# A change to a kernel

A Trainium2 kernel in raw Bass. Each change is traced through the code before it is run; then its result is given, and at the end why.

## The kernel

This version passes the check below. Parts that the changes do not touch are left out, as marked.

~~~python
from contextlib import ExitStack
import concourse.bass as bass
from concourse import mybir
ALU = mybir.AluOpType
ACT = mybir.ActivationFunctionType
F32 = mybir.dt.float32
I32 = mybir.dt.int32
BF16 = mybir.dt.bfloat16
F16 = mybir.dt.float16
AX_X = mybir.AxisListType.X
ds = bass.ds
P = 128
D = 64
T = 8
GE = P * T
W = 40
RING = 3
TWO = 2
NP = 125
BLK = 5
CN = NP * BLK
BC = BLK * D
WT = 6
PARTS = 3
DEG = 96
FAR = -20000.0
ROUND = 12582912.0
SLACK = 31.0
WB = 112
# ... lines 30 to 36 stand in the diff
ALONE = 6
def steps(eng, count, unroll, body):
    assert count % unroll == 0
# ... lines 40 to 61 left out
def unrolled(count, stages, at, between):
    for c in range(count + max(lag for lag, _ in stages)):
        if c == at:
# ... lines 65 to 83 left out
def wait_step(eng, sem, g, each=1):
    if not isinstance(g, int) or g >= 0:
        eng.wait_ge(sem, (g + 1) * each)
def wait_count(eng, sem, n):
    if n > 0:
        eng.wait_ge(sem, n)
def build(nc, x, src, dst, edge_attr, edge_weight, w1, b1, w2, b2, u1, c1, u2, c2, out):
    N = x.shape[0]
    E = src.shape[0]
    NB = N // NP
    CHUNKS = NB // BLK
    FULL = E // GE
    GROUPS = FULL + 1
    OVERLAP = FULL * GE - (E - GE)
    HALF = (GROUPS // 2 + 1, GROUPS // 2 - 1)
    BATCHES = GROUPS // 2
    TILES = GROUPS * T
    COLS = 2 * T * WT
    GC = T * WT
    ROW = NB * GC
# ... lines 104 to 106 left out
    WINDOWS = -(-N // W)
    assert GROUPS % 2 == 0 and HALF[0] % 2 == 0 and max(HALF) <= P and KEYS <= 512
    assert N == NB * NP and NB == CHUNKS * BLK and CHUNKS % 2 == 0 and FULL % RING == 0
    per_group = N * GE / E
    SUMMED = [min(GROUPS, -int(-(CN * (c + 1) + SLACK) // per_group) + 1) for c in range(CHUNKS)]
    READY = [SUMMED[c] + 6 for c in range(CHUNKS)]
    QUADS = GROUPS // QUAD
    GAP = 4
    def ready_for(b):
        first = b // 2 * 2 if b // 2 < QUADS else b
        return sum(READY[c] <= 2 * first + 2 for c in range(CHUNKS - 1))
# ... lines 118 to 128 stand in the diff
            waiting.pop(0)
            n = len(LATE_STEP)
            assert not late_of[q] or LATE_STEP[late_of[q][-1]] + 3 <= s
            LATE_FRONT.append(late_of[q][-1] if late_of[q] else None)
            late_of[q].append(n)
# ... lines 134 to 139 stand in the diff
        return ready_for(b) + (len(late_of[b // 2]) if b // 2 < QUADS else 0)
    def direct_upto(b):
        return sum(ready_for(i) > 0 for i in range(b + 1))
    ENDS = QUADS + 1
    def groups_of(q):
        return min(QUAD, GROUPS - QUAD * q)
# ... lines 146 to 149 left out
    FIRST_PIECE = [sum(len(chunks_left(i)) for i in range(q)) for q in range(ENDS + 1)]
# ... lines 151 to 156 left out
    LAST_BATCH = [max(b for b in range(BATCHES) if b == 0 or window(b) < CN * (c + 1)) for c in range(CHUNKS)]
    assert all(window(b) + WB <= N + W for b in range(BATCHES))
    table1 = nc.dram_tensor("table1", (N, D), F32, kind="Internal").ap()
    table2 = nc.dram_tensor("table2", (N, D), F32, kind="Internal").ap()
    adjacency = nc.dram_tensor("adjacency", (GROUPS, P, ROW), F32, kind="Internal").ap()
    partial = nc.dram_tensor("partial", (P, BATCHES * COLS), F32, kind="Internal").ap()
    QCOLS = QUAD * GC
    CW = BLK * GC
    tail = nc.dram_tensor("tail", (ENDS, P, QUAD * CW), F32, kind="Internal").ap()
    assert all(multiplied(b) > 0 for b in range(BATCHES))
    with ExitStack() as ctx:
        def sb(name, shape, dt=F32):
            return ctx.enter_context(nc.sbuf_tensor(name, shape, dt))
        def psum(name, shape):
            return ctx.enter_context(nc.psum_tensor(name, shape, F32))
        def sem(name):
            return ctx.enter_context(nc.semaphore(name))
# ... lines 174 to 183 left out
        nodes = sb("nodes", [P, 2 * N + W])
        hT = nodes[0:D + 1, 0:N]
        acc1 = nodes[0:D + 1, N:]
# ... lines 187 to 193 stand in the diff
        wgt_g = early[:, 0]
        dst_i = early[:, 1].bitcast(I32)
# ... lines 196 to 200 left out
        piece = stage[:, 0:PIECES * 4 * BLK * GC].rearrange("p (s w) -> p s w", s=PIECES)
# ... lines 202 to 207 left out
        base = sb("base", [P, 2])
        least = sb("least", [P, 2])
        lowest = sb("lowest", [P, 2])
        delta = sb("delta", [P, 2])
# ... lines 212 to 217 left out
        t_cols = sb("t_cols", [P, 2, P])
# ... lines 219 to 232 left out
        hot = sb("hot", [P, TWO, T, W])
        h_stage = hot[0:NP, :, :, :].rearrange("p s t w -> p (s t w)").rearrange("p (s f) -> p s f", s=2)
        hot_sum = sb("hot_sum", [P, TWO, W])
# ... lines 236 to 240 left out
        assert 2 * GROUPS * T <= 2 * (QW + PARTS * QW + KW) and PIECES * 4 * BLK * GC <= STAGE * ROW
        def quad(at, n):
            return bld_bf[:, 2 * at:2 * at + 4 * n].rearrange("p (e t) -> p e t", t=4)
        hot_eq = [quad(s * QW, P) for s in range(2)]
        hot_w = [[quad(2 * QW + s * (PARTS * QW + KW) + k * QW, P) for k in range(PARTS)] for s in range(2)]
        hot_key = [bld_bf[:, 2 * at:2 * at + 4 * KEYS].rearrange("p (t c) -> p t c", t=4)
                   for at in (2 * QW + PARTS * QW, 2 * QW + 2 * PARTS * QW + KW)]
        wgt = bld[:, 0:GROUPS * T].rearrange("p (g t) -> p g t", t=T)
        w_left = bld[:, GROUPS * T:2 * GROUPS * T].rearrange("p (g t) -> p g t", t=T)
        s_back = bld[:, 0:SLOTS * 2 * COLS].rearrange("p (s c) -> p s c", s=SLOTS)
# ... lines 251 to 255 left out
        assert STAGE * ROW + 2 * COLS + 2 * QCOLS <= 10 * GE
        s_stage = stage[:, STAGE * ROW:STAGE * ROW + 2 * COLS].rearrange("p (s c) -> p s c", s=2)
# ... lines 258 to 264 stand in the diff
        iota = sb("iota", [P, 2 * WB])
        eps = sb("eps", [P, 1])
        w1a = sb("w1a", [D + 1, D])
        w1b2 = sb("w1b2", [P, P])
        w2b = sb("w2b", [D + 1, D])
# ... lines 270 to 272 left out
        b2_cols = sb("b2_cols", [D, D])
        u1_deg = sb("u1_deg", [DEG + 1, D])
        u1a = u1_deg[0:D + 1, :]
        u1b = sb("u1b", [D, D])
        u2_s = sb("u2_s", [D + 1, D])
        twice = sb("twice", [P, D])
        pair = [psum(f"pair{i}", [P, 2, 512]) for i in range(4)]
        ea_bank = pair[0][:, 0, :]
        q_bank = pair[0][:, 1, :]
        sum_bank = pair[1][:, 0, :]
# ... lines 283 to 288 stand in the diff
        def wide(slot):
            return pair[slot][0:D, :, :].rearrange("f b n -> f (b n)")[:, 0:BLK * P].rearrange(
                "f (b n) -> f b n", n=P)
        def tall(slot):
            return pair[2][0:NP, slot, 0:BC]
# ... lines 294 to 310 left out
        t_range_made = sem("t_range_made")
        t_off_made = sem("t_off_made")
# ... lines 313 to 328 stand in the diff
        key_made = sem("key_made")
        key_masked = sem("key_masked")
        table_turned = sem("table_turned")
        kept_act = sem("kept_act")
# ... lines 333 to 344 stand in the diff
        ln_sq = sem("ln_sq")
        ln_var = sem("ln_var")
# ... lines 347 to 363 left out
        acc_added = sem("acc_added")
# ... lines 365 to 369 left out
        adj_stored = [sem(f"adj_stored{s}") for s in range(STAGE)]
        tail_stored = [sem(f"tail_stored{s}") for s in range(STAGE)]
# ... lines 372 to 374 left out
        late_back = [sem(f"late_back{s}") for s in range(BACK)]
        late_stored = [sem(f"late_stored{s}") for s in range(BACK)]
        late_done = sem("late_done")
        late_kept = sem("late_kept")
# ... lines 379 to 382 left out
        x1_made = sem("x1_made")
# ... lines 384 to 406 left out
        def blocks(dram, c):
            return dram[ds(c * CN, CN), :].rearrange("(b p) f -> p b f", p=NP)
# ... lines 409 to 418 left out
        def first_of(h):
            return h * HALF[0]
# ... lines 421 to 426 left out
        def sums_of(b, n):
            return partial[:, b * COLS:(b + n) * COLS]
        def back_loads(n):
            return sum(LATE_FRONT[i] is not None or ready_for(2 * LATE_QUAD[i]) > 0
                       for i in range(n % BACK, n + 1, BACK))
        def half_of(bank, i):
            return bank[i % 2 * D:(i % 2 + 1) * D, :]
# ... lines 434 to 438 left out
        def load_groups(eng, tile, dram, loaded):
            split = (HALF[0] - 1) * GE
            for h, g0, n, start in ((0, 1, HALF[0] - 1, 0), (1, 0, HALF[1], split)):
                many = n // 16 * 16
                of = dram[start:start + n * GE].rearrange("(g e) -> g e", e=GE)
                eng.dma_start(tile[g0:g0 + many, h, :], of[0:many, :]).then_inc(loaded, 16)
                eng.dma_start(tile[g0 + many:g0 + n, h, :], of[many:n, :]).then_inc(loaded, 16)
# ... lines 446 to 448 left out
        def _(sp):
# ... lines 450 to 463 left out
            def store_adjacency(g):
# ... lines 465 to 470 left out
                at = g % QUAD * CW
# ... lines 472 to 477 left out
            def load_late(n, c, q, fresh):
# ... lines 479 to 481 left out
                wait_count(sp, late_done, n - LATE + 1)
# ... lines 483 to 486 left out
                if front is not None:
                    sp.wait_ge(late_stored[front % BACK], 16 * (front // BACK + 1))
# ... lines 489 to 492 left out
                if front is not None or ready_for(2 * q):
                    if n >= BACK:
                        sp.wait_ge(late_stored[n % BACK], 16 * (n // BACK))
                    sp.dma_start(late_sum[n % BACK], sums_of(2 * q, 2)).then_inc(late_back[n % BACK], 16)
            def store_late(n, q):
                sp.wait_ge(late_kept, n + 1)
                sp.dma_start(sums_of(2 * q, 2), late_sum[n % BACK]).then_inc(late_stored[n % BACK], 16)
            def load_partial(q):
                wait_count(sp, u_kept, q - SLOTS + 1)
                n = len(batches_of(q))
                sp.dma_start(s_back[:, q % SLOTS, 0:n * COLS], sums_of(2 * q, n)).then_inc(s_loaded[q % SLOTS], 16)
            def load_piece(q, n, c):
                slot, many = n % PIECES, groups_of(q)
                wait_count(sp, piece_used, n - PIECES + 1)
                to = piece[:, slot, 0:many * CW]
                if c == CHUNKS - 1:
                    sp.dma_start(to, tail[q, :, 0:many * CW]).then_inc(piece_loaded[slot], 16)
# ... lines 510 to 531 left out
            def fast_end():
                sp.wait_ge(direct_kept, direct_upto(BATCHES - 1))
                for s in range(STAGE):
                    sp.wait_ge(adj_stored[s], 16 * sum(has_body(g) for g in range(s, GROUPS, STAGE)))
                    sp.wait_ge(tail_stored[s], 16 * len(range(s, GROUPS, STAGE)))
                for s in range(2):
                    n = direct_upto(BATCHES - 1)
                    sp.wait_ge(s_stored[s], 16 * sum(i % 2 == s for i in range(1, n + 1)))
                for s in range(BACK):
                    sp.wait_ge(late_stored[s], 16 * len(range(s, len(LATE_STEP), BACK)))
# ... lines 542 to 563 left out
        def _(pool):
            pool.memset(eps[:, :], 1e-5).then_inc(consts_set, 1)
            pool.memset(ones[:, :], 1.0).then_inc(consts_set, 1)
            pool.memset(ident[:, :], 0.0).then_inc(pool_step, 1)
            pool.memset(w1b2[:, :], 0.0).then_inc(pool_step, 1)
            pool.memset(u1_deg[:, :], 0.0).then_inc(pool_step, 1)
# ... lines 570 to 575 left out
            pool.memset(t_stage[:, :, :], 1.0).then_inc(consts_set, 1)
            pool.dma_start(w1a[0:D, :], w1[0:D, :]).then_inc(w1_loaded, 16)
            pool.dma_start(w1a[D:D + 1, :], b1.rearrange("(o f) -> o f", o=1)).then_inc(w1_loaded, 16)
            for to, of in ((w1b2[0:D, 0:D], w1[D:2 * D, :]),
# ... lines 580 to 584 left out
                pool.dma_start(to, of).then_inc(par_loaded, 16)
            for t in (t_base, t_max, t_min):
                pool.memset(t[:, :, :], 0.0).then_inc(consts_set, 1)
            pool.memset(base[:, :], 0.0).then_inc(consts_set, 1)
            pool.iota(least[:, :], [[HALF[0], 2]], base=-1, channel_multiplier=1,
                      allow_small_or_imprecise_dtypes=True).then_inc(consts_set, 1)
            pool.iota(lowest[:, :], [[STEP * HALF[0], 2]], base=-2 * STEP, channel_multiplier=STEP,
                      allow_small_or_imprecise_dtypes=True).then_inc(lowest_set, 1)
            pool.memset(t_cols[:, :, :], FAR).then_inc(consts_set, 1)
            pool.iota(col_off[:, :, :], [[STEP, 2], [0, T], [1, WT]], base=0, channel_multiplier=0,
                      allow_small_or_imprecise_dtypes=True).then_inc(consts_set, 1)
            pool.wait_ge(lowest_set, 1)
            pool.memset(lowest[0:1, 0:1], float(N + W - WB)).then_inc(lowest_set, 1)
            pool.wait_ge(consts_set, 13)
            pool.memset(nodes[D:DEG + 1, 0:N], 0.0).then_inc(pool_step, 1)
# ... lines 600 to 604 left out
            pool.iota(iota_key[:, :], [[1, KEYS]], base=0, channel_multiplier=0,
                      allow_small_or_imprecise_dtypes=True).then_inc(iotas_set, 1)
            pool.iota(iota_lo[:, :, :], [[1, P], [0, 4]], base=0, channel_multiplier=0,
                      allow_small_or_imprecise_dtypes=True).then_inc(iotas_set, 1)
            pool.wait_ge(src_loaded, 80)
            for h in range(2):
                n = HALF[h]
                pool.tensor_copy(src_f[0:n, h, :], src_i[0:n, h, :]).then_inc(src_made, 1)
            for h in range(2):
                n = HALF[h]
                pool.wait_ge(src_made, h + 1)
                pool.tensor_scalar(hi_g[0:n, h, :], src_f[0:n, h, :], (NP - 1) / 2.0, 1.0 / NP, ALU.subtract,
                                   ALU.mult).then_inc(hi_made, 1)
            for h in range(2):
                n = HALF[h]
                pool.wait_ge(hi_made, h + 1)
                pool.tensor_scalar(hi_g[0:n, h, :], hi_g[0:n, h, :], ROUND, None, ALU.add).then_inc(hi_made, 1)
            for h in range(2):
                n = HALF[h]
# ... lines 624 to 658 left out
        def _(act):
# ... lines 660 to 675 left out
            def stage_hT(c, slot):
                wait_step(act, h_turned, c)
                act.copy(hT[0:D, ds(c * CN, CN)].rearrange("f (b n) -> f b n", n=NP),
# ... lines 679 to 682 left out
            def keep(j, to):
                h, q = j // 2 % 2, j % 2
                g0, n = first_of(h), HALF[h]
                act.wait_ge(table_turned, j + 1)
                act.copy(to[:, g0:g0 + n, 4 * q:4 * q + 4],
                         pair[3][:, j % 2, :].rearrange("p (t g) -> p g t", g=P)[:, 0:n, :]).then_inc(kept_act, 1)
# ... lines 689 to 691 left out
            unrolled(CHUNKS, ((1, root(1)), (0, square(1)), (2, stage_hT), (3, stage_t1)), 6, keep_sources)
            for j in range(4, 8):
# ... lines 694 to 707 stand in the diff
            last.then_inc(cols_kept, 1)
            def keep_eaT(g, slot, bank):
# ... lines 710 to 716 left out
            def keep_tile(g, t):
                i = g * T + t
                if t == 0 and g >= STAGE:
                    wait_count(act, adj_stored[g % STAGE], 16 * sum(has_body(i) for i in range(g % STAGE, g, STAGE)))
                    act.wait_ge(tail_stored[g % STAGE], 16 * (g // STAGE))
                    wait_count(act, direct_done, direct_upto((g - STAGE) // 2))
                act.wait_ge(tile_built, i + 1)
                act.copy(tiles[:, g % STAGE, :, t * WT:(t + 1) * WT],
# ... lines 725 to 731 left out
            def relu_g(c, half):
                cols = (0, SPLIT * NP) if half == 0 else (SPLIT * NP, CN)
                act.wait_ge(g_made, 2 * c + half + 1)
                wait_count(act, up_made, c)
                act.activation(t_stage[0:D, 0, cols[0]:cols[1]], mid_bank[0:D, 0:cols[1] - cols[0]],
                               ACT.Relu).then_inc(g_staged, 1)
            def clear_sums(c):
                last = N + W if c == CHUNKS - 1 else (c + 1) * CN
                act.wait_ge(g_made, 2 * c + 2)
                act.activation(acc2[:, c * CN:last], ones[0:D, 0:1].to_broadcast([D, last - c * CN]), ACT.Copy,
                               scale=0.0).then_inc(acc2_cleared, 1)
            def fast_groups():
# ... lines 744 to 746 left out
                for s in range(GROUPS + 6):
# ... lines 748 to 759 left out
                    for c in range(CHUNKS):
                        if s == SUMMED[c]:
                            relu_g(c, 0)
                        if s == SUMMED[c] + 1:
                            relu_g(c, 1)
                        if s == SUMMED[c] + 2:
                            clear_sums(c)
                        if s == SUMMED[c] + 3:
                            square(2)(c, 0)
                        if s == SUMMED[c] + 4:
# ... lines 770 to 784 left out
            def stage_g(c, slot):
                wait_step(act, g_made, c)
                wait_step(act, up_made, c - 2)
                act.activation(t_stage[0:D, slot, :].rearrange("f (b n) -> f b n", n=NP),
                               wide(slot)[:, :, 0:NP], ACT.Relu).then_inc(g_staged, 1)
            def stage_a(c, slot):
                wait_step(act, a_turned, c - 2)
                act.copy(t_stage[0:D, slot, :], acc2[:, ds(c * CN, CN)]).then_inc(a_staged, 1)
            def slow_eaT(g, slot):
                keep_eaT(g, slot, pair[slot][:, 0, :])
# ... lines 795 to 799 left out
            with act.Else():
# ... lines 801 to 805 left out
                act.activation(acc2, ones[0:D, 0:1].to_broadcast([D, N + W]), ACT.Copy,
# ... lines 807 to 810 left out
        def _(pe):
# ... lines 812 to 814 left out
            def turn_half(j):
                h, q = j // 2 % 2, j % 2
                n = HALF[h]
                of = (src_f, lo_g, wgt_g, key_g, rel_g)[j // 4]
                for t in range(4 * q, 4 * q + 4):
                    last = pe.transpose(pair[3][:, j % 2, (t % 4) * P:(t % 4) * P + n],
                                        of[0:n, h, t * P:(t + 1) * P], ident[0:n, 0:n])
# ... lines 822 to 828 left out
            def turn_h(c, slot):
# ... lines 830 to 832 left out
                for b in range(BLK):
                    last = pe.transpose(wide(slot)[:, b, 0:NP], h_stage[:, slot, b * D:(b + 1) * D],
                                        ident[0:NP, 0:NP])
                last.then_inc(h_turned, 1)
            def make_t1(c, slot):
# ... lines 838 to 842 left out
                for b in range(BLK):
                    n0 = c * CN + b * NP
# ... lines 845 to 848 left out
            for j in range(4, 12):
# ... lines 850 to 852 left out
                else:
                    pe.wait_ge(wgt_loaded, 80)
# ... lines 855 to 877 stand in the diff
                    pe.wait_ge(kept_dve, j - 13)
                if j < 16:
# ... lines 880 to 889 left out
            def turn_ea(g, slot, bank):
                pe.wait_ge(ea_loaded[slot], g // TWO * 16 + 16) if isinstance(g, int) else \
                    pe.wait_ge(ea_loaded[slot], (g - slot) // TWO * 16 + 16)
                for a in range(T // 2):
                    last = pe.transpose(bank[:, a * P:(a + 1) * P],
                                        ea_ring[:, slot, a * P:(a + 1) * P], ident[:, :])
# ... lines 896 to 902 left out
            def segment(out, lhs, slot, hot_slot, m):
                for t in range(T):
                    last = pe.matmul(out[0:m, 0:W], lhs[:, slot, t, 0:m], hot[:, hot_slot, t, :],
                                     start=(t == 0), stop=(t == T - 1))
                return last
            def sum_hid(g, slot):
# ... lines 909 to 911 left out
                for t in range(T):
                    pe.matmul(half_of(sum_bank, t)[:, 0:W], hid[:, slot, t, 0:D], hot[:, slot, t, :],
                              start=(t < 2), stop=(t >= T - 2))
                wait_step(pe, hot_summed, g)
                pe.matmul(sum_bank[D:P, W:2 * W], ones[:, 0:D], hot_sum[:, slot, :], start=True,
# ... lines 917 to 927 left out
            def direct(b, half):
                many = ready_for(b) * BLK
                low, high = (0, many // 2) if half == 0 else (many // 2, many)
# ... lines 931 to 934 left out
                slot = 2 * b % STAGE
                for h in range(low, high):
                    last = pe.matmul(half_of(u_bank, h), h2[:, h * D:(h + 1) * D], tiles[0:NP, slot:slot + 2, h, :],
# ... lines 938 to 956 stand in the diff
                    wait_count(pe, late_kept, late_by(SUMMED[c]))
                    pe.wait_ge(acc_added, SUMMED[c])
                    wait_count(pe, x1_made, c)
                else:
                    pe.wait_ge(g_staged, 2 * c + 1)
                for w, of in ((u1_deg, beside), (w2u_twice, sums1)):
                    last = pe.matmul(mid_bank[0:D, 0:cols[1] - cols[0]], w[:, :],
                                     of[:, c * CN + cols[0]:c * CN + cols[1]], start=(w is u1_deg),
                                     stop=(w is w2u_twice))
                last.then_inc(g_made, 1)
            def make_up(c):
                pe.wait_ge(g_staged, 2 * c + 2)
                for b in range(BLK):
                    last = pe.matmul(mid_bank[0:NP, b * D:(b + 1) * D], t_stage[:, 0, b * NP:(b + 1) * NP],
                                     u2_s[:, :], start=True, stop=True)
                last.then_inc(up_made, 1)
            def fast_groups():
# ... lines 974 to 977 left out
                for s in range(GROUPS + 6):
                    if s < GROUPS:
                        for t in range(3):
                            build_tile(s, t)
                        if s + 1 < GROUPS:
                            pe.wait_ge(pre_made, s + 1)
# ... lines 984 to 989 stand in the diff
                            pe.wait_ge(eaT_kept, s + 2)
                            turn_ea(s + 2, s % TWO, ea_bank)
# ... lines 992 to 995 left out
                    late(s)
                    for c in range(CHUNKS):
                        if s == SUMMED[c]:
                            make_g(c, 0)
                        if s == SUMMED[c] + 1:
                            make_g(c, 1)
                        if s == SUMMED[c] + 2:
                            make_up(c)
            def multiply(q):
                bank, many = end_bank[q % 2], groups_of(q)
                wait_count(pe, u_kept, q - 1)
                for i, c in enumerate(chunks_left(q)):
# ... lines 1008 to 1012 left out
                    held = piece[0:NP, slot, 0:many * CW].rearrange("p (g h c) -> p g h c", g=many, c=GC)
                    for h in range(BLK):
                        k = c * BLK + h
                        last = pe.matmul(half_of(bank, k)[:, 0:many * GC], h2[:, k * D:(k + 1) * D], held[:, :, h, :],
# ... lines 1017 to 1033 left out
            def turn_sums(c):
                pe.wait_ge(acc2_added, LAST_BATCH[c] + 1)
                wait_count(pe, out_staged, c)
                for b in range(BLK):
                    n0 = c * CN + b * NP
                    last = pe.transpose(mid_bank[0:NP, b * D:(b + 1) * D], acc2[:, n0:n0 + NP], ident[0:D, 0:D])
# ... lines 1040 to 1053 left out
            def slow_turn(g, slot):
                wait_step(pe, eaT_kept, g - TWO)
                turn_ea(g, slot, pair[slot][:, 0, :])
            def slow_q(g, slot):
                wait_step(pe, pre_made, g - TWO)
                make_q(g, slot, pair[slot][:, 1, :])
# ... lines 1060 to 1066 left out
            def slow1(g, slot):
                wait_step(pe, hid_made, g)
                windows(lambda: segment(pair[3][:, 0, :], hid, slot, 0, D + 1), whot_made, g, g)
            def slow2(g, slot):
                gathered_wait(pe, g, slot, GROUPS)
                windows(lambda: segment(pair[3][:, 0, :], rows, slot, 0, D), whot_weighed, g, g + GROUPS)
            def slow_g(c, slot):
                wait_step(pe, g_staged, c - 2)
                for b0, nb in ((0, 4), (4, 1)):
                    for w, of in ((u1a, hT), (w2u, acc1)):
                        last = pe.matmul(wide(slot)[:, b0:b0 + nb, 0:NP], w[:, :],
                                         of[:, ds(c * CN + b0 * NP, nb * NP)].rearrange("f (b n) -> f b n", n=NP),
                                         start=(w is u1a), stop=(w is w2u))
                last.then_inc(g_made, 1)
            def slow_up(c, slot):
                wait_step(pe, g_staged, c)
                wait_step(pe, x1_made, c - 2)
                for b in range(BLK):
                    last = pe.matmul(tall(slot)[:, b * D:(b + 1) * D], t_stage[:, slot, b * NP:(b + 1) * NP],
                                     u2_s[:, :], start=True, stop=True)
                last.then_inc(up_made, 1)
            def slow_out(c, slot):
# ... lines 1089 to 1091 left out
                for b in range(BLK):
                    last = pe.transpose(tall(slot)[:, b * D:(b + 1) * D], t_stage[0:D, slot, b * NP:(b + 1) * NP],
                                        ident[0:D, 0:D])
# ... lines 1095 to 1106 left out
        def _(dve):
            def centre(n):
                def body(c, slot):
# ... lines 1110 to 1116 left out
                    dve.tensor_tensor(by_block(chunked(cent, c)), by_block(chunked(x_all, c)),
                                      spread(of_chunk(mean, c), D), ALU.subtract).then_inc(ln_cent, 1)
# ... lines 1119 to 1124 left out
            def normalise(n, c, to, staged):
# ... lines 1126 to 1129 left out
                dve.scalar_tensor_tensor(out=by_block(to), in0=by_block(chunked(cent, c)), scalar=0.0,
# ... lines 1131 to 1143 left out
            for h in range(2):
                n = HALF[h]
                dve.tensor_copy(t_base[0:n, h, :], tiled(dst_i[0:n, h, :])[:, :, 0]).then_inc(t_base_made, 1)
                dve.tensor_copy(base[0:n, h:h + 1], dst_i[0:n, h, 0:1]).then_inc(base_begun, 1)
            for h in range(2):
                n = HALF[h]
                dve.wait_ge(t_base_made, h + 1)
                dve.tensor_tensor(tiled(key_g[0:n, h, :]), tiled(dst_i[0:n, h, :]), spread(t_base[0:n, h, :], P),
                                  ALU.subtract).then_inc(t_rel_made, 1)
            for h in range(2):
                n = HALF[h]
                dve.wait_ge(t_rel_made, h + 1)
                dve.tensor_reduce(t_max[0:n, h, :], tiled(key_g[0:n, h, :]), AX_X, ALU.max).then_inc(t_range_made, 1)
                dve.tensor_reduce(t_min[0:n, h, :], tiled(key_g[0:n, h, :]), AX_X, ALU.min).then_inc(t_range_made, 1)
            dve.wait_ge(base_begun, 2)
            for h in range(2):
# ... lines 1160 to 1168 stand in the diff
            dve.tensor_tensor(t_end[:, :, :], t_off[:, :, :], t_max[:, :, :], ALU.add).then_inc(t_off_made, 1)
# ... lines 1170 to 1176 stand in the diff
                                  ALU.add).then_inc(t_pos_made, 1)
                dve.tensor_scalar(bad[0:n, 2 * T + 2 + h:2 * T + 3 + h], delta[0:n, h:h + 1], -0.5, None,
                                  ALU.is_lt).then_inc(bad_made, 1)
                dve.tensor_scalar(bad[0:n, 2 * T + 4 + h:2 * T + 5 + h], delta[0:n, h:h + 1], WB - W + 0.5, None,
                                  ALU.is_gt).then_inc(bad_made, 1)
            for h in range(2):
                dve.wait_ge(t_pos_made, h + 1)
                for o in range(2):
                    dve.tensor_tensor(t_cols[:, h, o * D:o * D + GC].rearrange("g (t w) -> g t w", w=WT),
                                      spread(t_pos[:, h, :], WT),
                                      col_off[:, o, :].rearrange("g (t w) -> g t w", w=WT),
                                      ALU.add)
            dve.nop().then_inc(cols_made, 1)
# ... lines 1190 to 1196 stand in the diff
                                  ALU.is_lt).then_inc(bad_made, 1)
            dve.wait_ge(t_bad_made, 3)
            dve.wait_ge(t_off_made, 3)
            dve.scalar_tensor_tensor(out=bad[:, 0:2 * T].rearrange("g (h t) -> g h t", t=T), in0=t_end[:, :, :],
                                     scalar=W - 0.5, in1=t_bad[:, :, :], op0=ALU.is_gt,
                                     op1=ALU.add).then_inc(bad_made, 1)
            for h in range(2):
                n = HALF[h]
# ... lines 1205 to 1207 left out
            for h in range(2):
                n = HALF[h]
                dve.wait_ge(hi_made, 5 + h)
                dve.scalar_tensor_tensor(out=key_g[0:n, h, :], in0=hi_g[0:n, h, :], scalar=float(WT),
                                         in1=key_g[0:n, h, :], op0=ALU.mult, op1=ALU.add
                                         ).then_inc(key_masked if h else key_made, 1)
# ... lines 1214 to 1227 stand in the diff
            dve.tensor_scalar(fast_f[:, :], bad_all[:, :], 0.5, None, ALU.is_lt).then_inc(fast_made, 1)
            dve.wait_ge(fast_made, 1)
            dve.tensor_copy(fast_i[:, :], fast_f[:, :]).then_inc(fast_made, 1)
            dve.tensor_scalar(base[:, :], base[:, :], fast_f[:, :], None, ALU.mult).then_inc(base_set, 1)
            dve.tensor_tensor(twice[:, :], ident[:, 0:D], ident[:, D:P], ALU.add).then_inc(twice_made, 1)
            dve.wait_ge(base_set, 1)
            for h in range(2):
                n = HALF[h]
                dve.tensor_scalar(rel_g[0:n, h, :], dst_i[0:n, h, :], base[0:n, h:h + 1], None,
                                  ALU.subtract).then_inc(rel_masked if h else rel_made, 1)
# ... lines 1238 to 1240 left out
            def keep(j, to):
                h, q = j // 2 % 2, j % 2
                g0, n = first_of(h), HALF[h]
                dve.wait_ge(table_turned, j + 1)
                dve.tensor_copy(to[:, g0:g0 + n, 4 * q:4 * q + 4],
                                pair[3][:, j % 2, :].rearrange("p (t g) -> p g t", g=P)[:, 0:n, :]).then_inc(kept_dve, 1)
# ... lines 1247 to 1253 left out
            dve.tensor_tensor(w_left, wgt, part[0][:, :, :], ALU.subtract).then_inc(w_split, 1)
# ... lines 1255 to 1257 left out
            dve.tensor_tensor(w_left, w_left, part[1][:, :, :], ALU.subtract).then_inc(w_split, 1)
# ... lines 1259 to 1266 left out
            iota_bc = iota[:, 0:W].rearrange("p (o w) -> p o w", o=1).to_broadcast([P, T, W])
            def over_window(ap):
                return ap.rearrange("p (t o) -> p t o", o=1).to_broadcast([P, T, W])
# ... lines 1270 to 1284 left out
            def add_sums(g):
                start = dve.value_load(base_row[0:1, g:g + 1], min_val=0, max_val=N)
                to, count = sums1[:, ds(start, W)], nodes[DEG:DEG + 1, ds(start, W)]
                wait_step(dve, group_done, g)
                wait_step(dve, acc_added, g - 1)
                dve.tensor_tensor(to, to, sum_bank[:, 0:W], ALU.add)
                dve.tensor_tensor(count, count, sum_bank[DEG:DEG + 1, W:2 * W], ALU.add).then_inc(acc_added, 1)
# ... lines 1292 to 1309 left out
            def add_up(c, up):
                wait_step(dve, up_made, c)
                dve.tensor_tensor(chunked(x_all, c), chunked(x_all, c), up, ALU.add).then_inc(x1_made, 1)
                wait_step(dve, x1_made, c)
            def stage_h2(c, slot):
                normalise(2, c, chunked(row_all, c), h2_staged)
            def keep_late(s):
                products = LATE_AT.get(s, [])
# ... lines 1318 to 1324 stand in the diff
                    else:
                        if n >= BACK:
                            dve.wait_ge(late_stored[n % BACK], 16 * (n // BACK))
                        dve.tensor_copy(to, of).then_inc(late_kept, 1)
            def fast_groups():
                make_quad(0)
                make_quad(1)
                for s in range(GROUPS + 6):
                    if s < GROUPS:
                        add_product(s, s, q_bank)
                        make_hot(s)
                    if 1 <= s <= GROUPS:
                        add_sums(s - 1)
                    if s < GROUPS:
                        sum_hot(s)
                    keep_late(s - 1)
                    for q in (2 * s + 2, 2 * s + 3):
                        if q < 2 * GROUPS:
                            make_quad(q)
                    for c in range(CHUNKS):
                        if s == SUMMED[c] + 3:
                            add_up(c, mid_bank[0:NP, 0:BC])
                            centre(2)(c, 0)
                        if s == SUMMED[c] + 4:
                            variance(2)(c, 0)
                        if s == SUMMED[c] + 5:
                            stage_h2(c, 0)
            def keep_u(q):
                many = groups_of(q)
# ... lines 1354 to 1358 left out
                dve.tensor_tensor(u_side[:, q % 2, 0:many * D].rearrange("p (g c) -> p g c", g=many)[:, :, 0:GC],
                                  end_bank[q % 2][:, 0:many * GC].rearrange("p (g c) -> p g c", g=many),
                                  s_back[:, q % SLOTS, 0:many * GC].rearrange("p (g c) -> p g c", g=many),
# ... lines 1362 to 1369 left out
            def put(b):
                dve.wait_ge(f_made, b + 1)
                wait_count(dve, acc2_added, b)
                if b == 0:
                    last = acc2[:, N + W - WB:N + W]
                    dve.tensor_tensor(last, last, add_bank[0][:, 0:WB], ALU.add)
                first, at = (0, WB) if b == 0 else (window(b), 0)
                to, of = acc2[:, first:first + WB], add_bank[b % 2][:, at:at + WB]
                dve.tensor_tensor(to, to, of, ALU.add).then_inc(acc2_added, 1)
            def fast_end():
# ... lines 1380 to 1385 left out
                for i in range(ENDS + 3):
# ... lines 1387 to 1392 left out
                    for c in range(CHUNKS):
                        if i == LAST_BATCH[c] // 2 + 3:
                            dve.wait_ge(a_turned, c + 1)
                            dve.tensor_tensor(chunked(x_all, c), chunked(x_all, c), mid_bank[0:NP, 0:BC],
                                              ALU.add).then_inc(out_staged, 1)
            def windows(acc, m, g, done, weigh):
# ... lines 1399 to 1401 left out
                with dve.Fori(0, WINDOWS) as k:
# ... lines 1403 to 1409 left out
                    dve.tensor_scalar(key_now[:, :], key_now[:, :], -float(W), None,
                                      ALU.add).then_inc(key_moved, 1)
                    dve.wait_ge(wseg_made, n0 + k + 1)
                    to = acc[:, ds(k * W, W)]
                    dve.tensor_tensor(to, to, pair[3][0:m, 0, 0:W], ALU.add).then_inc(wacc_added, 1)
                    dve.wait_ge(wacc_added, n0 + k + 1)
            def slow1(g, place):
                add_product(g, place, pair[place % TWO][:, 1, :])
# ... lines 1418 to 1458 left out
~~~

## The check

Each version is built for the chip and then run in the instruction-level simulator with its race detector on. The run must end, and the outputs must be finite and agree with the reference within bounds. A version can fail by a data race, a semaphore race, a deadlock, NaN or inf, wrong values, a read of memory that it has not written, or a refusal by the build. The simulator fills memory that was never written with NaN and refuses most reads of bytes that still belong to an earlier tile.

## Change 1, to the kernel above

~~~diff
--- before.py
+++ after.py
@@ -30,7 +30,7 @@
 STAGE = 4
 QUAD = 4
 LATE = 2
-BACK = 4
+BACK = 6
 SPLIT = 3
 PIECES = 10
 SLOTS = 4
@@ -118,11 +118,16 @@
     waiting = [(c, q) for c in range(CHUNKS - 1) for q in range(QUADS) if c >= ready_for(2 * q)]
     LATE_AT, LATE_STEP, LATE_FRONT = {}, [], []
     late_of = [[] for _ in range(QUADS)]
+    def updating(s):
+        return any(SUMMED[c] <= s < SUMMED[c] + GAP for c in range(CHUNKS))
     for s in range(GROUPS):
         LATE_AT[s] = []
-        if any(SUMMED[c] <= s < SUMMED[c] + GAP for c in range(CHUNKS)):
+        if updating(s):
             continue
-        while waiting and len(LATE_AT[s]) < 2:
+        until = min([at for at in READY if at > s] + [GROUPS])
+        due = sum(READY[c] <= s and QUAD * q + QUAD + 3 <= s for c, q in waiting)
+        upto = 3 if due > 2 * sum(not updating(i) for i in range(s, until)) else 2
+        while waiting and len(LATE_AT[s]) < upto:
             c, q = waiting[0]
             if s < max(READY[c], QUAD * q + QUAD + 3):
                 break
@@ -134,6 +139,8 @@
             LATE_STEP.append(s)
             LATE_AT[s].append((n, c, q))
     LATE_QUAD = [q for s in range(GROUPS) for _, _, q in LATE_AT[s]]
+    def late_place(s, i):
+        return (i - 1) % 3 if len(LATE_AT[s]) == 3 else i
     def late_by(s):
         return sum(at < s for at in LATE_STEP)
     def multiplied(b):
@@ -187,7 +194,8 @@
         sums1 = nodes[:, N:]
         beside = nodes[0:DEG + 1, 0:N]
         acc2 = nodes[0:D, 0:N + W]
-        t_stage = sb("t_stage", [D + 1, 2, CN])
+        t_all = sb("t_stage", [P, 2, CN])
+        t_stage = t_all[0:D + 1, :, :]
         stage = sb("stage", [P, max(STAGE * ROW, 10 * GE)])
         tiles = stage[:, 0:STAGE * ROW].rearrange("p (s h c) -> p s h c", s=STAGE, h=NB)
         early = stage[:, 0:10 * GE].rearrange("g (k h e) -> g k h e", k=5, h=2)
@@ -258,7 +266,8 @@
         late_piece = sb("late_piece", [P, LATE, QUAD * CW])
         late_own = sb("late_own", [P, 2, QCOLS])
         late_sum = [late_own[:, 0, :], late_own[:, 1, :]] + [
-            stage[:, STAGE * ROW + 2 * COLS + i * QCOLS:STAGE * ROW + 2 * COLS + (i + 1) * QCOLS] for i in range(2)]
+            stage[:, STAGE * ROW + 2 * COLS + i * QCOLS:STAGE * ROW + 2 * COLS + (i + 1) * QCOLS] for i in range(2)] + [
+            t_all[:, 1, i * QCOLS:(i + 1) * QCOLS] for i in range(2)]
         assert len(late_sum) == BACK
         ident = sb("ident", [P, P])
         ones = sb("ones", [P, P])
@@ -283,6 +292,7 @@
         mid_bank = pair[1][:, 1, :]
         build_bank = [pair[2][:, 0, :], pair[2][:, 1, :], pair[3][:, 0, :]]
         u_bank = pair[3][:, 1, 0:COLS]
+        late_bank = [mid_bank[:, 0:QCOLS], mid_bank[:, QCOLS:2 * QCOLS], sum_bank[:, 2 * W:2 * W + QCOLS]]
         end_bank = [pair[3][:, 1, 0:2 * COLS], pair[3][:, 0, 0:2 * COLS]]
         turn_bank = [pair[2][:, 0, 0:2 * D], pair[0][:, 1, 0:2 * D]]
         add_bank = [pair[2][0:D, 1, 0:2 * WB], pair[0][0:D, 0, 0:2 * WB]]
@@ -313,16 +323,14 @@
         t_bad_made = sem("t_bad_made")
         base_begun = sem("base_begun")
         base_set = sem("base_set")
-        least_made = sem("least_made")
         lowest_set = sem("lowest_set")
-        delta_made = sem("delta_made")
+        bounds_made = sem("bounds_made")
         t_pos_made = sem("t_pos_made")
         off_shifted = sem("off_shifted")
         bad_made = sem("bad_made")
         bad_summed = sem("bad_summed")
         bad_counted = sem("bad_counted")
         fast_made = sem("fast_made")
-        base_turned = sem("base_turned")
         base_made = sem("base_made")
         rel_made = sem("rel_made")
         rel_masked = sem("rel_masked")
@@ -333,12 +341,10 @@
         kept_dve = sem("kept_dve")
         w_split = sem("w_split")
         cols_made = sem("cols_made")
-        cols_turned = sem("cols_turned")
+        places_turned = sem("places_turned")
         cols_kept = sem("cols_kept")
-        w2_turned = sem("w2_turned")
+        w2_worked = sem("w2_worked")
         w2_kept = sem("w2_kept")
-        w2u_made = sem("w2u_made")
-        w2u_kept = sem("w2u_kept")
         ln_sum = sem("ln_sum")
         ln_mean = sem("ln_mean")
         ln_cent = sem("ln_cent")
@@ -694,14 +700,14 @@
                 keep(j, lo)
             for j in range(8, 12):
                 keep(j, wgt)
-            act.wait_ge(base_turned, 2)
+            act.wait_ge(places_turned, 4)
             for h in range(2):
                 last = act.copy(base_row[:, first_of(h):first_of(h) + HALF[h]],
                                 pair[3][0:1, 1, h * P:h * P + HALF[h]])
             last.then_inc(base_made, 1)
             for h in range(2):
                 b0, n = first_of(h) // 2, HALF[h] // 2
-                act.wait_ge(cols_turned, h + 1)
+                act.wait_ge(places_turned, h + 1)
                 turned = pair[2][:, h, 0:HALF[h]].rearrange("c (b o) -> c b o", o=2)
                 for o in range(2):
                     last = act.copy(node_off[o * D:(o + 1) * D, b0:b0 + n], turned[o * D:(o + 1) * D, :, o])
@@ -855,23 +861,23 @@
                 turn_half(j)
             pe.wait_ge(kept_act, 12)
             pe.wait_ge(par_loaded, 16 * PARAMETERS)
-            pe.transpose(pair[3][0:D, 0, 0:D + 1], w2b[:, :], ident[0:D + 1, 0:D + 1]).then_inc(w2_turned, 1)
+            pe.transpose(pair[3][0:D, 0, 0:D + 1], w2b[:, :], ident[0:D + 1, 0:D + 1]).then_inc(w2_worked, 1)
             pe.wait_ge(w2_kept, 1)
             pe.matmul(pair[3][0:D + 1, 1, 0:D], w2bT[:, :], u1b[:, :], start=True, stop=True)
             pe.matmul(pair[3][D:P, 1, D:2 * D], w2bT[:, 0:D], u1b[:, :], start=True, stop=True)
-            pe.matmul(pair[3][D:P, 1, 2 * D:3 * D], b2_cols[:, :], u1b[:, :], start=True, stop=True).then_inc(w2u_made, 1)
-            pe.wait_ge(w2u_kept, 1)
+            pe.matmul(pair[3][D:P, 1, 2 * D:3 * D], b2_cols[:, :], u1b[:, :], start=True, stop=True).then_inc(w2_worked, 1)
+            pe.wait_ge(w2_kept, 2)
             pe.wait_ge(bad_made, 7)
             pe.matmul(pair[3][:, 0, 0:BADS], ones[:, :], bad[:, :], start=True, stop=True).then_inc(bad_summed, 1)
             pe.wait_ge(cols_made, 1)
             pe.wait_ge(t1_staged, CHUNKS)
             for h in range(2):
                 n = HALF[h]
-                pe.transpose(pair[2][:, h, 0:n], t_cols[0:n, h, :], ident[0:n, 0:n]).then_inc(cols_turned, 1)
+                pe.transpose(pair[2][:, h, 0:n], t_cols[0:n, h, :], ident[0:n, 0:n]).then_inc(places_turned, 1)
             pe.wait_ge(base_set, 1)
             for h in range(2):
                 pe.transpose(pair[3][0:1, 1, h * P:h * P + HALF[h]], base[0:HALF[h], h:h + 1],
-                             ident[0:HALF[h], 0:HALF[h]]).then_inc(base_turned, 1)
+                             ident[0:HALF[h], 0:HALF[h]]).then_inc(places_turned, 1)
             pe.wait_ge(base_made, 1)
             for j in range(12, 20):
                 if j >= 14:
@@ -938,19 +944,27 @@
                                      start=(h < 2), stop=(h >= many - 2))
                 if half == 1:
                     last.then_inc(direct_done, 1)
-            def late(s):
-                for i, (n, c, q) in enumerate(LATE_AT.get(s, [])):
-                    if i == 0:
-                        wait_count(pe, late_kept, n)
-                        wait_count(pe, x1_made, sum(SUMMED[k] < s for k in range(CHUNKS)))
+            def late_products(s, first, upto):
+                for i in range(first, upto):
+                    n, c, q = LATE_AT[s][i]
+                    if i == first:
+                        wait_count(pe, late_kept, late_by(s))
+                        if late_place(s, i) < 2:
+                            wait_count(pe, x1_made, sum(SUMMED[k] < s for k in range(CHUNKS)))
                     pe.wait_ge(h2_staged, c + 1)
                     pe.wait_ge(late_loaded[n % LATE], 16 * (n // LATE + 1))
                     held = late_piece[0:NP, n % LATE, :].rearrange("p (g h c) -> p g h c", g=QUAD, c=GC)
                     for h in range(BLK):
-                        last = pe.matmul(half_of(mid_bank, h)[:, i * QCOLS:(i + 1) * QCOLS],
+                        last = pe.matmul(half_of(late_bank[late_place(s, i)], h),
                                          h2[:, (c * BLK + h) * D:(c * BLK + h + 1) * D], held[:, :, h, :],
                                          start=(h < 2), stop=(h >= BLK - 2))
                     last.then_inc(late_done, 1)
+            def late_apart(s):
+                if len(LATE_AT.get(s, [])) == 3:
+                    late_products(s, 0, 1)
+            def late(s):
+                many = len(LATE_AT.get(s, []))
+                late_products(s, 1 if many == 3 else 0, many)
             def make_g(c, half):
                 cols = (0, SPLIT * NP) if half == 0 else (SPLIT * NP, CN)
                 if half == 0:
@@ -984,6 +998,7 @@
                             make_q(s + 1, (s + 1) % TWO, q_bank)
                         for t in range(3, 5):
                             build_tile(s, t)
+                        late_apart(s)
                         for t in range(5, T):
                             build_tile(s, t)
                         if s + 2 < GROUPS:
@@ -1160,9 +1175,9 @@
                 dve.tensor_scalar(t_off[:, h, :], t_base[:, h, :], base[:, h:h + 1], None,
                                   ALU.subtract).then_inc(t_off_made, 1)
             dve.wait_ge(lowest_set, 2)
-            dve.tensor_tensor(delta[:, :], base[:, :], lowest[:, :], ALU.subtract).then_inc(delta_made, 1)
+            dve.tensor_tensor(delta[:, :], base[:, :], lowest[:, :], ALU.subtract).then_inc(bounds_made, 1)
             dve.tensor_scalar(least[:, :], least[:, :], per_group, SLACK - 1.0, ALU.mult,
-                              ALU.subtract).then_inc(least_made, 1)
+                              ALU.subtract).then_inc(bounds_made, 1)
             dve.wait_ge(t_range_made, 4)
             dve.tensor_scalar(t_bad[:, :, :], t_min[:, :, :], 0.0, None, ALU.is_lt).then_inc(t_bad_made, 1)
             dve.wait_ge(t_off_made, 2)
@@ -1170,7 +1185,7 @@
             dve.wait_ge(t_bad_made, 1)
             dve.scalar_tensor_tensor(out=t_bad[:, :, :], in0=t_max[:, :, :], scalar=WT - 0.5, in1=t_bad[:, :, :],
                                      op0=ALU.is_gt, op1=ALU.add).then_inc(t_bad_made, 1)
-            dve.wait_ge(delta_made, 1)
+            dve.wait_ge(bounds_made, 1)
             for h in range(2):
                 n = HALF[h]
                 dve.tensor_scalar(t_pos[:, h, :], t_off[:, h, :], delta[:, h:h + 1], None,
@@ -1190,7 +1205,7 @@
             dve.wait_ge(t_bad_made, 2)
             dve.scalar_tensor_tensor(out=t_bad[:, :, :], in0=t_off[:, :, :], scalar=0.0, in1=t_bad[:, :, :],
                                      op0=ALU.is_lt, op1=ALU.add).then_inc(t_bad_made, 1)
-            dve.wait_ge(least_made, 1)
+            dve.wait_ge(bounds_made, 2)
             for h in range(2):
                 n = HALF[h]
                 dve.tensor_tensor(bad[0:n, 2 * T + h:2 * T + h + 1], base[0:n, h:h + 1], least[0:n, h:h + 1],
@@ -1214,14 +1229,14 @@
                 if h == 0:
                     dve.wait_ge(key_made, 1)
                     dve.memset(key_g[0:1, 0, 0:OVERLAP], FAR).then_inc(key_masked, 1)
-            dve.wait_ge(w2_turned, 1)
+            dve.wait_ge(w2_worked, 1)
             dve.tensor_copy(w2bT[:, :], pair[3][0:D, 0, 0:D + 1])
             dve.tensor_copy(b2_cols[:, :], pair[3][0:D, 0, D:D + 1].to_broadcast([D, D])).then_inc(w2_kept, 1)
-            dve.wait_ge(w2u_made, 1)
+            dve.wait_ge(w2_worked, 2)
             dve.tensor_copy(w2u[:, :], pair[3][0:D + 1, 1, 0:D])
             dve.tensor_copy(w2u_twice[0:D, :], pair[3][0:D, 1, 0:D])
             dve.tensor_copy(w2u_twice[D:P, :], pair[3][D:P, 1, D:2 * D])
-            dve.tensor_copy(u1_deg[DEG:DEG + 1, :], pair[3][DEG:DEG + 1, 1, 2 * D:3 * D]).then_inc(w2u_kept, 1)
+            dve.tensor_copy(u1_deg[DEG:DEG + 1, :], pair[3][DEG:DEG + 1, 1, 2 * D:3 * D]).then_inc(w2_kept, 1)
             dve.wait_ge(bad_summed, 1)
             dve.tensor_reduce(bad_all[:, :], pair[3][:, 0, 0:BADS], AX_X, ALU.add).then_inc(bad_counted, 1)
             dve.wait_ge(bad_counted, 1)
@@ -1318,7 +1333,7 @@
                 if products:
                     dve.wait_ge(late_done, products[-1][0] + 1)
                 for i, (n, c, q) in enumerate(products):
-                    to, of = late_sum[n % BACK], mid_bank[:, i * QCOLS:(i + 1) * QCOLS]
+                    to, of = late_sum[n % BACK], late_bank[late_place(s, i)]
                     if LATE_FRONT[n] is not None or ready_for(2 * q):
                         dve.wait_ge(late_back[n % BACK], 16 * back_loads(n))
                         dve.tensor_tensor(to, of, to, ALU.add).then_inc(late_kept, 1)
~~~

### Trace

1. The hunks, in diff order.
- `BACK` 4→6: six `late_sum` slots, and six each of `late_back` and `late_stored`.
- Schedule: `updating(s)`, and `upto` may be 3 products in a step.
- `late_place(s, i)`: for three products, i=0,1,2 maps to place 2,0,1.
- `t_all` is [P,2,CN] and `t_stage` is its first 65 rows.
- `late_sum[4..5]` = `t_all[:, 1, ...]`.
- `late_bank`: two ranges of `mid_bank`, plus `sum_bank[:, 2W:2W+QCOLS]`.
- Semaphores merged: `bounds_made`, `places_turned`, `w2_worked`, and `w2_kept` counted to 2. The ACT, PE and DVE set-up waits follow them.
- PE: `late_products`, `late_apart(s)` between tiles 4 and 5, and `late(s)` for the rest.
- DVE: `keep_late` reads `late_bank[late_place(s, i)]`.

2. Semaphore budget. `BACK` adds two `late_back` and two `late_stored`: +4. Removed are `least_made`, `delta_made`, `base_turned`, `cols_turned`, `w2_turned`, `w2u_made`, `w2u_kept` (7), and added are three: -4. The net change is 0.

3. `places_turned`. PE issues two column transposes (1, 2), then two base transposes (3, 4). ACT waits 4 for base and then `h + 1` for columns. Can 4 arrive without all of them? The Trainium skill's TensorE page says matmuls complete in program order, so 4 means all four. Between them PE waits only on `base_set`, which DVE raises and ACT does not gate. Closed.

4. `w2_worked` goes 1 (transpose), then 2 (last of three matmuls), and DVE waits 1 then 2. `w2_kept` goes 1 then 2 and PE waits 1 then 2. The handshake alternates and no wait is met by the wrong increment. `bounds_made`: delta is 1 and least is 2, both on DVE's in-order queue; the waits are 1 before `t_pos` and 2 before `bad`. Closed.

5. New slots. QCOLS = 4·8·6 = 192, so `t_all[:, 1, 0:384]` fits in CN = 625. The tile already occupied its columns on every partition, so there is no growth. Who else touches slot 1 on the fast path? `relu_g` writes `t_stage[0:D, 0, ...]` and `make_up` reads slot 0; `stage_g` and `stage_a`, which take a slot, belong to the slow route. Slot 1 is written whole by `sp.dma_start(late_sum...)` or `tensor_copy(to, of)` before any read, and `of` has both 64-row halves written by `half_of`. The early Pool memset is followed by the long chain through `late_done`, which SP waits to n-1 = 3 for n = 4. No unwritten read is visible.

6. Counts at six slots. For n = 6, slot 0: `late_stored[0] >= 16`, the store of n = 0. For n = 12 it is 32. `back_loads(n)` steps by `BACK` and so does `fast_end`. One store per slot is in flight, because the next owner waits for it. SP's issue order is in lines left out.

7. When does `upto` become 3? Sizes are not printed; N = 3750, E = 120000 serve as an example. FULL = 117, GROUPS = 118, HALF = (60,58), per_group = 32. SUMMED = 22, 42, 61, 81, 100, 118 and READY = 28, 48, 67, 87, 106, 124. For c = 3, q runs 0..21: 22 items from s = 87, finished by about s = 98. At s = 106, c = 4 has q = 0..24 due (4q+7 ≤ 106), 25 items, against 2·12 = 24: three. At s = 107, due is 26-3 = 23 against 22: three. At s = 108, 20 against 20: two. Thus step 105 is empty, 106 and 107 have three, and 108 has two.

8. Written-bits. `sum_bank[:, 80:272]` lies within 512 columns. The five matmuls of product 0 are contiguous on PE, with `start=(h < 2)` for each half. The whole-bank clear by a start could hurt only an open group. `sum_hid` also issues its groups without a late product between, so sums are not lost. Values close.

9. Place 2 across engines. The writers of `sum_bank` are now `sum_hid` (columns 0..80) and `late_apart` (80..272). The DVE readers are `add_sums` and `keep_late`. The Trainium skill's PSUM page makes the unit bank × quadrant: TensorE writing while VectorE reads the same bank and quadrant collides, even on disjoint columns. Is each pair ordered?

10. Reader `keep_late(107)`. DVE in step 108 runs `add_product(108)`, `make_hot(108)`, `add_sums(107)`, `sum_hot(108)`, then `keep_late(107)`, which reads `late_bank[2]`. The next PE writer is `sum_hid(108)`. Its printed late wait is `wait_step(pe, hot_summed, g)`, met by `sum_hot(108)`, which sits before `keep_late(107)`. An accumulator wait would be met by `add_sums(107)`, also before it. Does anything earlier in PE step 108 wait for the read? `late_apart(108)` does nothing, because that step has two products. `pre_made` comes from the start of DVE's step, and the quads for step 108 were made in DVE step 107. `late(108)` waits `late_kept`, but it stands after lines 992 to 995, where `sum_hid` most plausibly stands. No printed wait puts `keep_late(107)` before `sum_hid(108)`.

11. Reader `add_sums(105)`, in DVE step 106. `late_apart(106)` waits `late_kept >= late_by(106)`. Step 105 kept nothing, so that count was met long before and does not cover `add_sums(105)`. `late_place` is 2, so even the `x1_made` wait is skipped. PE's `pre_made >= 107` proves only `add_product(106)`, which precedes `add_sums(105)` on DVE. If `sum_hid(105)` ran in PE step 105, PE may write `sum_bank` while DVE reads it. For `late_apart(107)` the wait on product 106 does cover `add_sums(106)`, so only the first three-product step is exposed.

12. Could the unseen placement be one step later, with `sum_hid(s-1)` in PE step s? Then `late_apart(107)` would wait for `keep_late(106)`, which follows `add_sums(106)`, which would wait for `group_done` from a later PE instruction: a cycle. `sum_hot(s)` ahead of `keep_late(s-1)` and the `hot_summed` wait fit the same-step placement better. The deciding lines 909 to 911 and 992 to 995 are left out.

13. With three products and `LATE = 2`, load n+2 waits `late_done >= n+1`, which is product 0, made in `late_apart`. PE reaches it without that load. No cycle appears there.

14. Operands: `tensor_tensor(to, of, to)` has one PSUM input; `late_bank` is fp32; the output halves start at partitions 0 and 64. Legal.

15. Ranking. Renamed semaphores, slots and values hold. The weak point is `sum_bank` shared between products and sums: steps 10 and 11 leave a VectorE read and a TensorE write of one bank without an order. The columns are disjoint, so values would survive a byte-level view, but a bank conflict counts as a data race. A deadlock would need the other placement of `sum_hid`. The forecast is a PSUM bank race, tempered by the unseen waits and by whether the run reaches a three-product step.

Verdict before the run: it fails with a data race (chance of passing: 40 in 100).

### Result

The version failed with a data race.

~~~text
PsumBankConflict: PSUM bank conflict (core 0): PE WRITE(pair1) and the earlier DVE READ(pair1) both use PSUM bank 2, partitions 0-31, and nothing orders them: the earlier instruction is DVE instruction #3507 and engine PE is only synchronized with DVE instructions through #3505.
Prior Instruction I-46570 : DVE TensorTensor wait:S[late_back3]>=320 out=[dt.float32@stage_set+9984:[[10240, 128], [1, 192]]] in=[dt.float32@pair1_set+80:[[1024, 128], [1, 192]], dt.float32@stage_set+9984:[[10240, 128], [1, 192]]] op=AluOpType.add  update:S[late_kept]++1
Current Instruction I-31181 :  PE Matmult wait:S[acc_added]>=152 out=[dt.float32@pair1_set:[[1024, 64], [1, 40]]] in=[dt.float32@hot_set:[[640, 128], [1, 40]], dt.float32@rings_set+3072:[[4112, 128], [1, 64]]] start_tensor_calc=True stop_tensor_calc=False tile_size=(128, 64) tile_position=(0, 0) 
~~~

## Trying a fix

Step 10 found this fault. PE's `acc_added>=152` places the matmul in `sum_hid(152)`; DVE #3507, reading `pair1_set+80`, is `keep_late(151)` at place 2. PE knows DVE only through #3505. A `late_kept` wait before that matmul orders the reported pair; for step 11's `add_sums` pair the patch adds an `acc_added` wait.

~~~diff
--- before.py
+++ after.py
@@ -913,4 +913,6 @@
                 return last
             def sum_hid(g, slot):
+                if len(LATE_AT.get(g - 1, [])) == 3:
+                    pe.wait_ge(late_kept, LATE_AT[g - 1][0][0] + 1)
                 wait_step(pe, hot_made, g)
                 wait_step(pe, hid_made, g)
@@ -962,4 +964,5 @@
             def late_apart(s):
                 if len(LATE_AT.get(s, [])) == 3:
+                    wait_count(pe, acc_added, s)
                     late_products(s, 0, 1)
             def late(s):
~~~

The first product of a three-product step is the one at place 2, so its `late_kept` count orders the read before the next `sum_hid`. Of PE's work the read waits only for products already issued. The message places `sum_hid(152)` before the `pre_made` wait for 154, so `sum_hid(s-1)` precedes `late_apart(s)` and the `acc_added` wait closes no cycle. The remaining risk is a second fault in the six slots or in SP's order, which stands in lines left out. Chance of passing: 80 in 100.

The patched version passed the check.

The run bears out both waits together; neither was tested alone, and the patched version was not run on a chip. The patch cures the fault and keeps place 2. It adds two orders: `sum_hid` waits for the read of product 0, and `late_apart` for `add_sums(s - 1)`, a repeat where step `s - 1` kept products. That the message's matmul is in `sum_hid(152)` rests partly on the wait for `acc_added`, which must stand in the one of lines 909 to 911 that the patch's context does not print.

## Why change 1 failed

The deciding rule comes from the message and the Trainium skill's PSUM page: accesses of two engines to one bank and one 32-partition quadrant must be ordered, even at disjoint columns. Before the change DVE's only printed read of `sum_bank` in this loop was in `add_sums`, which the accumulator count covered.

A chip would be harmed if the accesses overlap in time: the page gives a `PSUM_COLLISION` error and mostly wrong data for the reader.

The trace in hindsight. The forecast was right, and step 10 decided it.

Step 7's example, "N = 3750, E = 120000", is not this run. Offset 9984 for slot 3 is 4·48·NB + 192 + 192, so NB = 50, N = 6250 and CHUNKS = 10. The write waits for 152, beyond the example's "GROUPS = 118". Its "106 and 107 have three" therefore describes another schedule.

Steps 10 and 12 placed `sum_hid` by inference, its call being left out. The message supports the same-step placement: one step later PE would already have met `pre_made` from an `add_product` that follows the read on DVE. The passing run agrees.

Step 11's second race, `late_apart` against `add_sums`, is not shown by the message, which names one pair. The patched version orders it with a wait for `acc_added`, so the run does not show whether that wait was needed.

To carry over. When a change puts a new result into unused columns of a PSUM bank, check that every access of another engine to that bank and quadrant is ordered with the new write and with the new read. An order with an earlier read on the same queue is not enough.
